# Two transformer layers: relative-position and differential attention with routed experts

A Trainium2 kernel in Tile, and a series of changes to it. Each change is traced through the code, then its result is given.

The kernel runs eight `Sequence` objects, two layers times four batches, each cut into 16 attention steps (four head groups times four pairs of token tiles) whose key blocks are the numbered `slots` of one long schedule. `at` places planned work in a slot's list, and `after` appends follow-up work while a slot is being traced. TensorE writes scores, transposes and projections into PSUM banks of `ps_s`, `ps_t` and `ps_o`; VectorE and ScalarE empty them; GpSimd does much of the elementwise work and the indirect DMAs; most plain DMAs are issued on `nc.sync`. Layer-1 experts sort token rows into `xsd`, run gathered weights over tiles of 128 rows, store to `ysd` and pick the rows back. Dependencies follow the order in which accesses are traced, and the pools limit how many tiles of a tag are live.

## The inputs

The reference program's inputs, by name, type and shape:

~~~text
L0_attn_x: float32 [4, 1024, 128]
L0_attn_Wq: float32 [128, 128]
L0_attn_bq: float32 [128]
L0_attn_Wk: float32 [128, 128]
L0_attn_bk: float32 [128]
L0_attn_Wv: float32 [128, 128]
L0_attn_bv: float32 [128]
L0_attn_Wo: float32 [128, 128]
L0_attn_bo: float32 [128]
L0_attn_rel_table: float32 [255, 8]
L0_ffn_gate_w: float32 [128, 8]
L0_ffn_gate_b: float32 [8]
L0_ffn_expert_w: float32 [8, 128, 128]
L0_ffn_expert_b: float32 [8, 128]
L1_attn_Wq: float32 [128, 128]
L1_attn_Wk: float32 [128, 128]
L1_attn_Wv: float32 [128, 128]
L1_attn_Wo: float32 [128, 128]
L1_attn_lq1: float32 [8]
L1_attn_lk1: float32 [8]
L1_attn_lq2: float32 [8]
L1_attn_lk2: float32 [8]
L1_ffn_router_w: float32 [8, 128]
L1_ffn_w1: float32 [8, 256, 128]
L1_ffn_b1: float32 [8, 256]
L1_ffn_w2: float32 [8, 128, 256]
L1_ffn_b2: float32 [8, 128]
~~~

## The kernel

This version passes the check below. Parts that the changes do not touch are left out, as marked.

~~~python
import math
from contextlib import ExitStack
import concourse.bass as bass
import concourse.tile as tile
from concourse import mybir
from concourse._compat import with_exitstack
from concourse.masks import make_identity
F32 = mybir.dt.float32
BF16 = mybir.dt.bfloat16
I32 = mybir.dt.int32
U32 = mybir.dt.uint32
AF = mybir.ActivationFunctionType
ALU = mybir.AluOpType
AX = mybir.AxisListType
P = 128
NB = 4
NT = 8
S = NT * P
NH = 16
HD = 8
HG = 4
NG = NH // HG
NQ = 4
NE = 8
FF = 256
EPS = 1e-5
LAMBDA_INIT = 0.8 - 0.6 * math.exp(-0.3 * 6)
FMAX = 3.4028234663852886e38
FLOOR = -3.4028232635611926e38
MASK = -3.0e38
GW = 512
BW = 3 * P
NS = 72
NR = 75
VW = P + NE
PT = 2 * NT + NE - 1
TRASH = PT * P
WR = 4 * P + 2
QP = 5
@with_exitstack
def tile_two_layers(ctx: ExitStack, tc: tile.TileContext, a: dict, out: bass.AP):
    nc = tc.nc
    keep = ctx.enter_context(tc.tile_pool(name="keep", bufs=1))
    kept = ctx.enter_context(tc.tile_pool(name="kept", bufs=1, space=bass.MemoryType.DRAM))
    x1d = [kept.tile([P, NT, P], F32, tag=f"x1d{b}", name=f"x1d{b}") for b in range(NB)]
    g1d = [kept.tile([P, NT, P], F32, tag=f"g1d{b}", name=f"g1d{b}") for b in range(NB)]
    flag = keep.tile([1, 1], I32, tag="flag", name="flag")
# ... lines 48 to 53 left out
def both_layers(ctx, tc, a, out, x1d, g1d, flag):
    nc = tc.nc
    const = ctx.enter_context(tc.tile_pool(name="const", bufs=1))
    one = ctx.enter_context(tc.tile_pool(name="one", bufs=1))
    two = ctx.enter_context(tc.tile_pool(name="two", bufs=2))
    three = ctx.enter_context(tc.tile_pool(name="three", bufs=3))
    four = ctx.enter_context(tc.tile_pool(name="four", bufs=4))
    six = ctx.enter_context(tc.tile_pool(name="six", bufs=6))
    dram = ctx.enter_context(tc.tile_pool(name="dram", bufs=2, space=bass.MemoryType.DRAM))
    dconst = ctx.enter_context(tc.tile_pool(name="dconst", bufs=1, space=bass.MemoryType.DRAM))
    ps_t = ctx.enter_context(tc.tile_pool(name="ps_t", bufs=2, space=bass.MemoryType.PSUM))
    ps_s = ctx.enter_context(tc.tile_pool(name="ps_s", bufs=3, space=bass.MemoryType.PSUM))
    ps_o = ctx.enter_context(tc.tile_pool(name="ps_o", bufs=1, space=bass.MemoryType.PSUM))
    def bank():
        return ps_s.tile([P, 512], F32, tag="s", name="bank")
    def small(shape, tag, dtype=F32):
        return two.tile(shape, dtype, tag=tag, name=tag)
    def big(name, shape=(P, NT, P), dtype=F32):
        return four.tile(list(shape), dtype, tag="big", name=name)
    def over(t, shape):
        return t.unsqueeze(2).to_broadcast(shape)
    ident = const.tile([P, P], F32, tag="ident", name="ident")
    make_identity(nc, ident)
    identb = const.tile([P, P], BF16, tag="identb", name="identb")
    nc.vector.tensor_copy(identb, ident)
    def load(shape, tag, src, pool=None):
        t = (pool or const).tile(shape, F32, tag=tag, name=tag)
        nc.scalar.dma_start(t, src)
        return t
    def transposed(dst, srcs, act=False):
        for k in range(0, len(srcs), 4):
            part = srcs[k : k + 4]
            ps = bank()
            for m, src in enumerate(part):
                nc.tensor.transpose(ps[:, m * P : (m + 1) * P], src, ident)
            (nc.scalar.copy if act else nc.vector.tensor_copy)(
                dst[:, k : k + len(part), :],
                ps[:, : len(part) * P].rearrange("p (m f) -> p m f", f=P),
            )
    def column(name):
        return load([P, 1], name, a[name].rearrange("(p o) -> p o", o=1))
    def spread(name, n):
        return load([P, n], name, a[name].partition_broadcast(P))
# ... lines 97 to 104 left out
    for pre in ("L0_attn_", "L1_attn_"):
        nat = two.tile([P, 4, P], F32, tag="part", name="wnat")
        for m, w in enumerate(("Wq", "Wk", "Wv", "Wo")):
            nc.sync.dma_start(nat[:, m, :], a[pre + w])
        wt = const.tile([P, 4, P], F32, tag=pre + "wt", name=pre + "wt")
        transposed(wt, [nat[:, m, :] for m in range(4)])
        layers.append(wt)
        wv = const.tile([P, VW], F32, tag=pre + "wv", name=pre + "wv")
# ... lines 113 to 122 left out
    ones = const.tile([P, 1], F32, tag="ones", name="ones")
    nc.vector.memset(ones, 1.0)
    size = const.tile([P, 2 * NB], F32, tag="size", name="size")
    order = const.tile([P, NE], F32, tag="order", name="order")
# ... lines 127 to 133 left out
    def triangle(tag, pattern, channel):
        wide = one.tile([P, P], F32, tag="wide", name="wide")
# ... lines 136 to 145 left out
        t = const.tile([P, P], BF16, tag=tag, name=tag)
# ... lines 147 to 150 left out
    onesb = const.tile([P, P], BF16, tag="onesb", name="onesb")
    nc.gpsimd.memset(onesb, 1.0)
    before = const.tile([P, P], BF16, tag="before", name="before")
    up_to = const.tile([P, NE, NE], F32, tag="up_to", name="up_to")
    nc.gpsimd.memset(up_to, 1.0)
    tiles_at = const.tile([P, PT], F32, tag="tiles_at", name="tiles_at")
    own_row = const.tile([P, 1], F32, tag="own_row", name="own_row")
# ... lines 158 to 178 left out
    rel = const.tile([P, 256], F32, tag="rel", name="rel")
    bias_l = const.tile([P, 1], F32, tag="bias_l", name="bias_l")
    bias_r = const.tile([P, 1], F32, tag="bias_r", name="bias_r")
    fs = const.tile([NS, 256], BF16, tag="fs", name="fs")
    def position_table():
        flip = one.tile([P, P], F32, tag="wide", name="flip")
# ... lines 185 to 195 left out
        for n, at, nat in tables:
            rep = one.tile([n, NH, HD], F32, tag=f"relrep{at}", name="relrep")
# ... lines 198 to 209 left out
    def position_pieces():
        own = one.tile([NS, 3], F32, tag="own", name="own")
# ... lines 212 to 214 left out
        diff = one.tile([P, 4, P], F32, tag="wn", name="diff")[:NS, 0:2, :]
        diff = diff.rearrange("p m f -> p (m f)")
        nc.vector.tensor_scalar(diff, rel[:NS, :], rel[:NS, 0:1], None, ALU.subtract)
        for y in range(3):
            piece = three.tile([NS, 256], BF16, tag="fpiece", name="fpiece")
# ... lines 220 to 230 left out
    lam = const.tile([P, 1], F32, tag="lam", name="lam")
    lv = [spread(f"L1_attn_{v}", HD) for v in ("lq1", "lk1", "lq2", "lk2")]
    wd = dconst.tile([NE * P, WR], F32, tag="wd", name="wd")
    raw = {}
    def load_expert(e):
        raw[e] = nat = one.tile([P, 4, P], F32, tag="wn", name="w1n")
        nc.sync.dma_start(
            nat[:, 0:2, :], a["L1_ffn_w1"][e].rearrange("(c p) h -> p c h", p=P)
        )
        nc.sync.dma_start(nat[:, 2:4, :], a["L1_ffn_w2"][e].rearrange("h (c f) -> h c f", f=P))
    def turn_expert(e):
        nat = raw.pop(e)
        t = two.tile([P, 4, P], F32, tag="part", name="w1t")
        transposed(t, [nat[:, m, :] for m in range(4)])
        def store():
            nc.sync.dma_start(wd[e * P : (e + 1) * P, : 4 * P], t.rearrange("p m f -> p (m f)"))
        after(1, store)
    def layer1_smalls():
# ... lines 249 to 251 left out
        b1t = one.tile([P, 2 * NE], F32, tag="b1t", name="b1t")
# ... lines 253 to 256 left out
        dots = one.tile([P, 2], F32, tag="dots", name="dots")
# ... lines 258 to 261 left out
        ex = one.tile([P, 2], F32, tag="lexp", name="lexp")
# ... lines 263 to 266 left out
    for m in range(2):
        pair = []
        for side in "lr":
            t = const.tile([P, HG, S], BF16, tag=f"ks{side}{m}", name=f"ks{side}{m}")
# ... lines 271 to 273 left out
    for m in range(2):
        t = const.tile([P, HG, GW], F32, tag=f"pos{m}", name=f"pos{m}")
        pos_tiles.append(t)
    skews = []
    for m in range(3):
        t = dconst.tile([P, HG, GW], F32, tag=f"skew{m}", name=f"skew{m}")
        skews.append(t)
    o_ps = ps_o.tile([P, 512], F32, tag="o", name="o")
    nc.vector.memset(o_ps, 0.0)
    turns = {"ks": 0, "pos": 0, "skew": 0, "weights": 0, "picked": 0}
    xnd = [dconst.tile([S, P], F32, tag=f"xnd{m}", name=f"xnd{m}") for m in range(2)]
    xsd = [dconst.tile([TRASH + P, P], F32, tag=f"xsd{m}", name=f"xsd{m}") for m in range(2)]
    ysd = [dconst.tile([TRASH + P, P], F32, tag=f"ysd{m}", name=f"ysd{m}") for m in range(2)]
# ... lines 287 to 294 left out
    def after(n, f):
        if clock[0] is None or n == 0:
            f()
        else:
            todo.setdefault(clock[0] + n, []).append(f)
    def constant_parts():
        row = big("row", (NR - NS, S), BF16)
        nc.vector.memset(row, 1.0)
        for pair in stacks:
            for t in pair:
                full = [NR - NS, HG, S]
                nc.scalar.dma_start(t[NS:NR], row.unsqueeze(1).to_broadcast(full))
        for t in pos_tiles:
            nc.gpsimd.memset(t[:, :, BW:], 0.0)
        for t in skews:
            nc.scalar.dma_start(t[:, :, 0:P], pos_tiles[0][:, :, BW:])
    def zero_pairs():
        zero = pos_tiles[0][:, 0:1, BW:].to_broadcast([P, PT + 1, P])
        for t in xsd:
            nc.scalar.dma_start(t.rearrange("(n p) d -> p n d", p=P), zero)
        for t in ysd:
            nc.scalar.dma_start(t[TRASH:], pos_tiles[0][:, 0, BW:])
    def turn(what, tiles):
        turns[what] += 1
        return tiles[(turns[what] - 1) % len(tiles)]
    class Sequence:
        def __init__(self, layer, b):
            self.layer, self.b, self.projected = layer, b, {}
    class Step:
        def __init__(self, q, g, t):
            self.q, self.g, self.t = q, g, t
            n = NT if q.layer == 0 else 2 * t + 2
            blocks = list(range(n))
            if q.layer == 0:
                blocks.sort(key=lambda j: (j not in (2 * t, 2 * t + 1), abs(2 * j - 4 * t - 1) > 3))
            self.blocks = blocks
            self.pos, self.sp, self.mx = {}, {}, None
    def load_x(q):
        if q.layer == 0 and q.b == 0:
            q.x = x0
            return
        q.x = big("x")
        nc.sync.dma_start(q.x, source(q))
    def source(q):
        if q.layer == 0:
            return a["L0_attn_x"][q.b].rearrange("(n p) d -> p n d", p=P)
        return x1d[q.b]
    def inverse_root(r, v, n, pool=nc.gpsimd):
        pool.tensor_scalar(v, v, 1.0 / n, EPS, ALU.mult, ALU.add)
        n = v.shape[1]
        finite = one.tile([P, 64], F32, tag="finite", name="finite")[:, :n]
        pool.tensor_scalar(finite, v, FMAX, None, ALU.is_le)
        pool.tensor_scalar(v, v, FMAX, None, ALU.min)
        half = one.tile([P, 64], I32, tag="halved", name="halved")[:, :n]
        t = one.tile([P, 64], F32, tag="newton", name="newton")[:, :n]
        def guess():
            nc.vector.tensor_scalar(half, v.bitcast(I32), 1, None, ALU.logical_shift_right)
            nc.vector.tensor_scalar(
                r.bitcast(I32), half, -1.0, float(0x5F3759DF), ALU.mult, ALU.add
            )
        def refine():
            for _ in range(3):
                pool.tensor_tensor(t, r, r, ALU.mult)
                pool.tensor_tensor(t, t, v, ALU.mult)
                pool.tensor_scalar(t, t, -0.5, 1.5, ALU.mult, ALU.add)
                pool.tensor_tensor(r, r, t, ALU.mult)
            pool.tensor_tensor(r, r, finite, ALU.mult)
        after(4, guess)
        after(5, refine)
    def layernorm(q, square=nc.gpsimd):
        x, full = q.x, [P, NT, P]
        mean, var, rstd = (small([P, NT], t) for t in ("mean", "var", "rstd"))
        q.xn = xn = big("xn")
        sq = big("sq")
        def centre():
            nc.vector.tensor_scalar(mean, mean, 1.0 / P, None, ALU.mult)
            nc.vector.tensor_tensor(xn, x, over(mean, full), ALU.subtract)
        nc.vector.tensor_reduce(mean, x, AX.X, ALU.add)
        after(1, centre)
        after(2, lambda: square.tensor_tensor(sq, xn, xn, ALU.mult))
        after(5, lambda: nc.vector.tensor_reduce(var, sq, AX.X, ALU.add))
        after(6, lambda: inverse_root(rstd, var, P))
        after(13, lambda: nc.vector.tensor_tensor(xn, xn, over(rstd, full), ALU.mult))
        if q.layer == 1:
            q.xnd = xnd[q.b % 2].rearrange("(n p) d -> p n d", p=P)
            after(14, lambda: nc.sync.dma_start(q.xnd, xn))
    def transpose_xn(q, k):
        if k == 0:
            q.xnT = two.tile([P, NT, P], F32, tag="xnT", name="xnT")
        half = range(4 * k, 4 * k + 4)
        transposed(q.xnT[:, 4 * k : 4 * k + 4, :], [q.xn[:, n, :] for n in half])
    def project(q, which, k):
        wt = layers[q.layer]
        flat = q.xnT.rearrange("p n t -> p (n t)")
        if k == 0:
            dsts = [big("QT" if which == 0 else "KT", (P, S))]
            if q.layer == 0 and which == 1:
                dsts.append(big("KR", (P, S)))
            q.projected[which] = dsts
        dsts = q.projected[which]
        cols = slice(k * 512, (k + 1) * 512)
        ps = bank()
        nc.tensor.matmul(ps, lhsT=wt[:, which, :], rhs=flat[:, cols], start=True, stop=True)
        if which == 0 and q.layer == 0:
            nc.vector.tensor_scalar(dsts[0][:, cols], ps, bq, HD**-0.5, ALU.add, ALU.mult)
        elif which == 0:
            nc.scalar.activation(dsts[0][:, cols], ps, AF.Copy, scale=HD**-0.5)
        elif q.layer == 0:
            nc.vector.tensor_scalar(dsts[0][:, cols], ps, bias_l, None, ALU.add)
            nc.vector.tensor_scalar(dsts[1][:, cols], ps, bias_r, None, ALU.add)
        else:
            nc.scalar.copy(dsts[0][:, cols], ps)
    def values_of(q, blocks):
        wide, n = (HD + 1, NH) if q.layer == 0 else (2 * HD + 1, NH // 2)
        if blocks[0] == 0:
            va = two.tile([P, NT, NH * (HD + 1)], F32, tag="va", name="va")
            q.va = va[:, :, : n * wide].rearrange("p j (h w) -> p j h w", w=wide)
            nc.gpsimd.memset(q.va[:, :, :, 0:1], 1.0)
            q.lg = small([P, NT, NE], "lg")
        ps = bank()
        for m, k in enumerate(blocks):
            nc.tensor.matmul(
                ps[:, m * VW : (m + 1) * VW],
                lhsT=q.xnT[:, k, :],
                rhs=wvs[q.layer],
                start=True,
                stop=True,
            )
        for m, k in enumerate(blocks):
            part = ps[:, m * VW : m * VW + P].rearrange("p (h d) -> p h d", h=n)
            dst = q.va[:, k, :, 1:]
            if q.layer == 0:
                bias = bv.rearrange("p (h d) -> p h d", h=n)
                nc.vector.tensor_tensor(dst, part, bias, ALU.add)
            else:
                nc.vector.tensor_copy(dst, part)
        raw = ps[:, : len(blocks) * VW].rearrange("p (m w) -> p m w", w=VW)[:, :, P:]
        dst = q.lg[:, blocks[0] : blocks[-1] + 1, :]
        if q.layer == 0:
            full = [P, len(blocks), NE]
            nc.vector.tensor_tensor(dst, raw, gate_b.unsqueeze(1).to_broadcast(full), ALU.add)
        else:
            nc.vector.tensor_copy(dst, raw)
    def sizes(q, which, x):
        nc.scalar.activation(
            big("squares", (P, S)),
            x,
            AF.Square,
            accum_out=size[:, 2 * q.b + which : 2 * q.b + which + 1],
        )
    def split(q, which, engines=((nc.gpsimd.tensor_copy, nc.gpsimd),) * 2, width=S):
        if which == 0:
            q.qd = dram.tile([NH * QP * HD, S], BF16, tag="qd", name="qd")
            work = [(q.projected[0][0], q.qd, QP)]
        else:
            q.kd = [
                dram.tile([NH * 3 * HD, S], BF16, tag=f"kd{m}", name=f"kd{m}")
# ... lines 452 to 455 left out
        for (x, d, n), (copy, engine) in zip(work, engines):
            if q.layer == 1:
                after(slot, lambda x=x: sizes(q, which, x))
            view = d.rearrange("(h y d) t -> h y d t", y=n, d=HD)
            for lo in range(0, S, width):
                cols = slice(lo, lo + width)
                state = {"src": x[:, cols]}
                def piece(y, view=view[..., cols], n=n, state=state, copy=copy):
                    t = four.tile([P, S], BF16, tag="piece", name=f"piece{y}")
                    state["piece"] = t = t[:, :width]
                    copy(t, state["src"])
                    def store():
                        for at in range(y, n, 3):
                            nc.sync.dma_start(view[:, at], t)
                    after(2 + q.layer, store)
                def remainder(state=state, engine=engine):
                    if "rest" not in state:
                        state["rest"] = big("rest", (P, S))[:, :width]
                    engine.tensor_tensor(state["rest"], state["src"], state["piece"], ALU.subtract)
                    state["src"] = state["rest"]
                for y in range(3):
# ... lines 477 to 481 left out
    def first_max(lg, tag):
        full = [P, NT, NE]
        mx, first = small([P, NT], tag + "mx"), small([P, NT], tag + "first")
        at, hot = one.tile(full, F32, tag="r_at", name="r_at"), small(full, tag + "hot")
        orders = order.unsqueeze(1).to_broadcast(full)
        work = [
            lambda: nc.vector.tensor_reduce(mx, lg, AX.X, ALU.max),
            lambda: nc.vector.tensor_tensor(at, lg, over(mx, full), ALU.is_equal),
            lambda: nc.vector.tensor_tensor(at, at, orders, ALU.mult),
            lambda: nc.vector.tensor_reduce(first, at, AX.X, ALU.min),
            lambda: nc.vector.tensor_tensor(hot, orders, over(first, full), ALU.is_equal),
        ]
        return mx, hot, work
    def route(q):
# ... lines 496 to 499 left out
        if q.layer == 1:
            rest = one.tile(full, F32, tag="rest8", name="rest8")
# ... lines 502 to 522 left out
    def pair_rows(q, hot1, hot2):
        full = [P, NT, NE]
        tiny = lambda shape, tag, dtype=F32: one.tile(shape, dtype, tag=tag, name=tag)
# ... lines 526 to 589 left out
    def turn_route(q, k):
        if k == 0:
            q.wT = one.tile([NE, S], F32, tag="wT", name="wT")
        ps = bank()
        for m in range(4):
            nc.tensor.transpose(ps[:NE, m * P : (m + 1) * P], q.w[:, 4 * k + m, :], ident)
        nc.vector.tensor_copy(q.wT[:, k * 512 : (k + 1) * 512], ps[:NE, :])
    def expert_bias(q, k):
        if k == 0:
            q.g = two.tile([P, NT, P], F32, tag="g", name="g")
# ... lines 600 to 612 left out
    def experts0(q, n, k):
# ... lines 614 to 621 left out
        part = two.tile([P, 4, P], F32, tag="part", name="part")
# ... lines 623 to 628 left out
        def add():
            nc.gpsimd.tensor_tensor(part[:, 0:2], part[:, 0:2], part[:, 2:4], ALU.add)
            for m in range(2):
                nc.gpsimd.tensor_tensor(q.g[:, n, :], q.g[:, n, :], part[:, m], ALU.add)
        after(1, add)
    def gather(dst, src, rows):
        nc.gpsimd.indirect_dma_start(
            out=dst,
            out_offset=None,
            in_=src,
            in_offset=bass.IndirectOffsetOnAxis(ap=rows, axis=0),
            bounds_check=src.shape[0] - 1,
            oob_is_err=False,
        )
    def load_tokens(q, k):
        q.again = one.tile([P, 4, P], F32, tag="wn", name="again")
        nc.sync.dma_start(q.again, q.xnd[:, 4 * k : 4 * k + 4, :])
    def sort_tokens(q, n, m):
        to = xsd[q.b % 2]
        nc.gpsimd.indirect_dma_start(
            out=to,
            out_offset=bass.IndirectOffsetOnAxis(ap=q.rows[m][:, n : n + 1], axis=0),
            in_=q.again[:, n % 4, :],
            in_offset=None,
            bounds_check=to.shape[0] - 1,
            oob_is_err=False,
        )
    def tiles_of(k):
        return range(4 * k, min(4 * k + 4, PT))
    def load_weights(q, n):
        q.weights[n] = turn("weights", weight_tiles)
        gather(q.weights[n], wd, q.weight_rows[:, n : n + 1])
    def load_pairs(q, r):
        q.pairs[r] = two.tile([P, 12, P], F32, tag="rows", name="pairs")
        view = xsd[q.b % 2].rearrange("(n p) d -> p n d", p=P)
        nc.sync.dma_start(q.pairs[r], view[:, 12 * r : 12 * r + 12, :])
    def turn_pairs(q, k):
        at, n = 4 * (k % 3), len(tiles_of(k))
        t = q.pairs[k // 3][:, at : at + n, :]
        transposed(t, [t[:, m, :] for m in range(n)], True)
    def hidden(q, k):
        x = q.pairs[k // 3]
        ps = ps_t.tile([P, 4, 2, P], F32, tag="st", name="hid_ps")
        q.hid[k] = h = four.tile([P, 4, 2, P], F32, tag="sp", name="hid")
        both = [(m, n, c) for m, n in enumerate(tiles_of(k)) for c in range(2)]
        for m, n, c in both:
            nc.tensor.matmul(
                ps[:, m, c, :],
                lhsT=q.weights[n][:, c * P : (c + 1) * P],
                rhs=x[:, n % 12, :],
                start=True,
                stop=True,
            )
        for m, n, c in both:
            bias = q.weights[n][:, 4 * P + c : 4 * P + c + 1]
            nc.scalar.activation(h[:, m, c, :], ps[:, m, c, :], AF.Gelu, bias=bias)
    def results(q, k):
        h = q.hid.pop(k)
        ps = bank()
        n = len(tiles_of(k))
        for m, at in enumerate(tiles_of(k)):
            for c in range(2):
                nc.tensor.matmul(
                    ps[:, m * P : (m + 1) * P],
                    lhsT=h[:, m, c, :],
                    rhs=q.weights[at][:, (2 + c) * P : (3 + c) * P],
                    start=(c == 0),
                    stop=(c == 1),
                )
        y = two.tile([P, 4, P], F32, tag="part", name="y_sb")
        nc.vector.tensor_copy(y[:, :n, :], ps[:, : n * P].rearrange("p (m f) -> p m f", f=P))
        view = ysd[q.b % 2].rearrange("(n p) d -> p n d", p=P)
        after(1, lambda: nc.sync.dma_start(view[:, 4 * k : 4 * k + n, :], y[:, :n, :]))
    def pick(q, n, m):
        y = turn("picked", picked_tiles)
        gather(y, ysd[q.b % 2], q.rows[m][:, n : n + 1])
        p = (q.p1, q.p2)[m][:, n : n + 1]
        g = q.g[:, n, :]
        after(5, lambda: nc.vector.scalar_tensor_tensor(g, y, p, g, ALU.mult, ALU.add))
    def gate(q):
        t = big("tanh")
        nc.scalar.activation(t, q.g, AF.Tanh, scale=0.5)
        after(1, lambda: nc.gpsimd.tensor_tensor(t, t, q.g, ALU.mult))
        after(2, lambda: nc.gpsimd.tensor_tensor(q.g, q.g, t, ALU.add))
        if q.layer == 1:
            after(5, lambda: nc.sync.dma_start(g1d[q.b], q.g))
    def load_keys(q, g):
        q.ks[g] = turn("ks", stacks)
        n = 0
        for t, d in zip(q.ks[g], q.kd):
            view = d.rearrange("(h r) t -> r h t", r=3 * HD)[:, g * HG : (g + 1) * HG, :]
            for s in range(3):
                after(n, lambda t=t, s=s, v=view: nc.sync.dma_start(t[24 * s : 24 * s + 24], v))
                n += 1
    def load_queries(st):
        q, g, t = st.q, st.g, st.t
        st.qs = six.tile([NR, HG, 2 * P], BF16, tag="qs", name="qs")
        view = q.qd.rearrange("(h r) t -> r h t", r=QP * HD)
        def rows(s):
            nc.sync.dma_start(
                st.qs[24 * s : 24 * s + 24],
                view[8 * s : 8 * s + 24, g * HG : (g + 1) * HG, t * 2 * P : (t + 1) * 2 * P],
            )
        for s in range(3):
            after(s, lambda s=s: rows(s))
    def first_key(i):
        return min(max(i - 1, 0), NT - 3)
    def position_rows(st, m, k):
        if k == 0:
            st.pos[m] = two.tile([P, HG, BW], F32, tag="rows", name="rows")
# ... lines 739 to 811 left out
    def score(ps, st, m, j, keys, lo, hi, start=True, stop=True):
        nc.tensor.matmul(
            ps,
            lhsT=st.qs[:NS, j, m * P : (m + 1) * P],
            rhs=keys[:NS, j, lo * P : hi * P],
            start=start,
            stop=stop,
        )
    def near0(st, m, j, lo, extra):
        left, right = st.q.ks[st.g]
        if j == 0:
            st.sp[m] = four.tile([P, HG * BW + P], F32, tag="sp", name="sp")
        ps = ps_s.tile([P, 512], F32, tag="s", name="s")
# ... lines 825 to 836 left out
    def far0(st, m, j, runs):
        ps = ps_s.tile([P, 512], F32, tag="s", name="s")
        at = 0
        for keys, run in zip(st.q.ks[st.g], runs):
            if run:
                n = len(run) * P
                score(ps[:, at : at + n], st, m, j, keys, run[0], run[-1] + 1)
                at += n
        nc.vector.tensor_reduce(largest(st)[:, m, j, 1:2], ps, AX.X, ALU.max)
    def masked(ps, mask, opens):
        nc.tensor.matmul(
            ps,
            lhsT=identb,
            rhs=mask.unsqueeze(1).to_broadcast([P, ps.shape[1], P]),
            start=opens,
            stop=not opens,
        )
    def causal1(st, m, heads, lo, wide, slot, n):
# ... lines 855 to 857 left out
        ps = ps_s.tile([P, 512], F32, tag="s", name="s")
# ... lines 859 to 872 left out
    def largest(st):
        if st.mx is None:
            ns = 2 if st.q.layer == 0 or st.t >= 2 else 1
            st.mx = four.tile([P, 2, HG, ns], F32, tag="mx", name="mx")
        return st.mx
    def maxima(st, m):
        if m == 0:
            st.nm = four.tile([P, 2, HG], F32, tag="nm", name="nm")
        nc.vector.tensor_reduce(st.nm[:, m], largest(st)[:, m], AX.X, ALU.max, negate=True)
    def lower(st, m, j):
        i = 2 * st.t + m
        lo = (max(i - 1, 0) - first_key(i)) * P
        hi = (min(i + 2, NT) - first_key(i)) * P
        cols = st.sp[m][:, j * BW + lo : j * BW + hi]
        nc.scalar.activation(cols, cols, AF.Identity, bias=st.nm[:, m, j : j + 1])
    def split_maxima(st):
        st.m3 = four.tile([P, 2, 3, HG], BF16, tag="m3", name="m3")
        rest = four.tile([P, 2, HG], F32, tag="mrest", name="mrest")
        src = st.nm
        for y in range(3):
            nc.vector.tensor_copy(st.m3[:, :, y, :], src)
            if y < 2:
                nc.vector.tensor_tensor(rest, src, st.m3[:, :, y, :], ALU.subtract)
                src = rest
    def spread_maxima(st):
        ps = ps_s.tile([P, 512], F32, tag="s", name="turned_m")
# ... lines 899 to 909 left out
    def turned_scores(st, jb):
        q, t = st.q, st.t
        keys = q.ks[st.g]
        ps = ps_t.tile([P, HG, 2 * P], F32, tag="st", name="st")
        skip = P if q.layer and jb == 2 * t + 1 else 0
        def direct(j, side, lo, hi, start=True, stop=True):
            nc.tensor.matmul(
                ps[:, j, lo * P : hi * P],
                lhsT=keys[side][:NR, j, jb * P : (jb + 1) * P],
                rhs=st.qs[:, j, lo * P : hi * P],
                start=start,
                stop=stop,
            )
# ... lines 923 to 950 left out
        eT = three.tile([P, HG, 2 * P], F32, tag="eT", name="eT")
# ... lines 952 to 966 left out
    def take_sums(st):
        st.os = two.tile([P, 2 * P], F32, tag="os", name="os")
        nc.vector.tensor_copy(st.os, o_ps[:, : 2 * P])
    def finish_step(st):
        q, g, t = st.q, st.g, st.t
        if g == 0 and t == 0:
            q.o = two.tile([P, NT, P], F32, tag="o_tok", name="o_tok")
        ps = ps_s.tile([P, 512], F32, tag="s", name="turned")
        for m in range(2):
            nc.tensor.transpose(
                ps[:, m * P : (m + 1) * P], st.os[:, m * P : (m + 1) * P], ident
            )
        rows = ps[:, : 2 * P].rearrange("p (m j w) -> p m j w", m=2, w=32)
        rinv = small([P, 2, HG], "rinv")
        nc.vector.reciprocal(rinv, rows[:, :, :, 0])
        o = q.o[:, 2 * t : 2 * t + 2, g * 32 : (g + 1) * 32]
        if q.layer == 0:
            nc.vector.tensor_tensor(
                o.rearrange("p m (j d) -> p m j d", d=HD),
                rows[:, :, :, 1 : 1 + HD],
                rinv.unsqueeze(3).to_broadcast([P, 2, HG, HD]),
                ALU.mult,
            )
            return
        second = rinv.rearrange("p m (h two) -> p m h two", two=2)[:, :, :, 1]
        nc.vector.tensor_scalar(second, second, lam, None, ALU.mult)
        both = three.tile([P, 2, HG, 2 * HD], F32, tag="both", name="both")
        nc.vector.tensor_tensor(
            both,
            rows[:, :, :, 1 : 1 + 2 * HD],
            rinv.unsqueeze(3).to_broadcast([P, 2, HG, 2 * HD]),
            ALU.mult,
        )
        halves = both.rearrange("p m (h two) d -> p m h two d", two=2)
        def first_less_second():
            for m in range(2):
                nc.gpsimd.tensor_tensor(
                    o[:, m].rearrange("p (h d) -> p h d", d=2 * HD),
                    halves[:, m, :, 0, :],
                    halves[:, m, :, 1, :],
                    ALU.subtract,
                )
        after(1, first_less_second)
    def norm_heads(q, groups, engine=nc.gpsimd):
        lo, n = groups[0] * 32, len(groups) * HG // 2
        rows = q.o[:, :, lo : lo + 16 * n].rearrange("p i (h d) -> p i h d", d=2 * HD)
        full = [P, NT, n, 2 * HD]
        sq = big("sq1")[:, :, : 16 * n].rearrange("p i (h d) -> p i h d", d=2 * HD)
        engine.tensor_tensor(sq, rows, rows, ALU.mult)
        ms, rms = (small([P, NT * NH // 2], t)[:, : NT * n] for t in ("ms", "rms"))
        by_head = [t.rearrange("p (i h) -> p i h", h=n) for t in (ms, rms)]
        many = by_head[1].unsqueeze(3).to_broadcast(full)
        after(4, lambda: nc.vector.tensor_reduce(by_head[0], sq, AX.X, ALU.add))
        after(5, lambda: inverse_root(rms, ms, 2 * HD, engine))
        after(11, lambda: engine.tensor_scalar(rms, rms, 1.0 - LAMBDA_INIT, None, ALU.mult))
        after(14, lambda: nc.vector.tensor_tensor(rows, rows, many, ALU.mult))
    def turn_o(q, k):
        if k == 0:
            q.oT = big("oT")
            q.xr = big("xr")
            nc.sync.dma_start(q.xr, source(q))
        half = range(4 * k, 4 * k + 4)
        transposed(q.oT[:, 4 * k : 4 * k + 4, :], [q.o[:, n, :] for n in half])
    def output(q, k):
        ps = bank()
        for m in range(4):
            nc.tensor.matmul(
                ps[:, m * P : (m + 1) * P],
                lhsT=q.oT[:, 4 * k + m, :],
                rhs=layers[q.layer][:, 3, :],
                start=True,
                stop=True,
            )
        half = slice(4 * k, 4 * k + 4)
        s = two.tile([P, 4, P], F32, tag="part", name="s_sb")
        part = ps.rearrange("p (m f) -> p m f", f=P)
        if q.layer == 0:
            nc.vector.tensor_tensor(s, part, bo.unsqueeze(1).to_broadcast([P, 4, P]), ALU.add)
        else:
            nc.vector.tensor_tensor(s, part, q.g[:, half, :], ALU.mult)
        def residual():
            engine = nc.vector if q is seqs[-1] else nc.gpsimd
            if q.layer == 0:
                engine.tensor_tensor(s, s, q.g[:, half, :], ALU.mult)
            engine.tensor_tensor(s, s, q.xr[:, half, :], ALU.add)
        def store():
            if q.layer == 0:
                nc.sync.dma_start(x1d[q.b][:, half, :], s)
            else:
                to = out[q.b, k * 512 : (k + 1) * 512, :]
                nc.sync.dma_start(to.rearrange("(n p) d -> p n d", p=P), s)
        after(1, residual)
        after(3, store)
    seqs = [Sequence(layer, b) for layer in range(2) for b in range(NB)]
    steps, begin, slots = [], [], []
    for q in seqs:
        q.ks, q.hid, q.pairs, q.weights = {}, {}, {}, {}
        q.first = len(slots)
        for g in range(NG):
            for t in range(NQ):
                st = Step(q, g, t)
                steps.append(st)
                begin.append(len(slots))
                slots += [(st, jb) for jb in st.blocks]
        q.last = len(slots)
    early = []
    def at(slot, f, where=None):
        slot = math.floor(slot)
        if slot < 0:
            early.append((slot, len(early), f))
        else:
            (todo if where is None else where).setdefault(slot, []).append(f)
    LEAD = {0: 5, 1: 7}
    RATE = {0: 2.0, 1: 2.0}
    due = float(len(slots))
    job_slots = []
    for n in reversed(range(len(steps))):
# ... lines 1084 to 1086 left out
        for k in reversed(range(len(jobs))):
            due = min(due - 1 / RATE[st.q.layer], begin[n] - LEAD[st.q.layer])
            times.append(due)
        job_slots.append((n, jobs, times[::-1]))
    for n, jobs, times in reversed(job_slots):
        st = steps[n]
        q = st.q
        first = times[0]
        if st.t == 0:
            free = begin[n - NQ] + 1 if n >= 2 * NQ else -len(slots)
            at(max(first - 14, free), lambda st=st: load_keys(st.q, st.g))
        at(first - (8 if q.layer else 18), lambda st=st: load_queries(st))
        if q.layer == 0:
            for m in range(2):
                need = times[8 * m]
# ... lines 1102 to 1115 left out
        s = math.floor(times[-1]) + 3
        at(s, lambda st=st: spread_maxima(st), urgent)
    def prepare(q):
        work = [(lambda: load_x(q), False), (lambda: layernorm(q), False)]
        work += [(lambda k=k: transpose_xn(q, k), True) for k in range(2)]
        for which in range(2):
            work += [(lambda w=which, k=k: project(q, w, k), True) for k in range(2)]
            work.append((lambda w=which: split(q, w), False))
        for blocks in (range(0, 3), range(3, 6), range(6, 8)):
            work.append((lambda blocks=blocks: values_of(q, blocks), True))
        return work
    def gates(q):
        work = [(lambda: route(q), False)]
        work += [(lambda k=k: turn_route(q, k), True) for k in range(2)]
        work += [(lambda k=k: expert_bias(q, k), True) for k in range(2)]
        if q.layer == 0:
            work += [
                (lambda n=n, k=k: experts0(q, n, k), True) for n in range(NT) for k in range(2)
            ]
        return work + [(lambda: gate(q), False)]
    def spread_over(lo, hi, work):
        free = [s for s in range(lo, hi) if s not in taken]
        n = sum(uses for _, uses in work)
        k = 0
        places = []
        for f, uses in work:
            s = free[min(len(free) * k // n, len(free) - 1)]
            at(s, f)
            places.append(s)
            if uses:
                taken.add(s)
                k += 1
        return places
# ... lines 1149 to 1152 left out
    for f, _ in first[2:6]:
        f()
    on_two = (nc.scalar.copy, nc.vector)
    split(seqs[0], 0, (on_two,), S // 2)
    for f, _ in first[7:9]:
# ... lines 1158 to 1164 left out
    for k, q in enumerate(seqs):
        if q is seqs[-1]:
            at(q.last - 16, lambda q=q: norm_heads(q, range(NG - 1)))
            at(q.last + 3, lambda q=q: norm_heads(q, [NG - 1], nc.vector))
        elif q.layer:
            at(q.last + 3, lambda q=q: norm_heads(q, range(NG)))
        tail = [(lambda q=q, m=m: turn_o(q, m), True) for m in range(2)]
        tail += [(lambda q=q, m=m: output(q, m), True) for m in range(2)]
        spread_over(q.last + (18 if q.layer else 9), q.last + (27 if q.layer else 28), tail)
    def sorted_experts(q):
        first = q.first
        for k in range(2):
            at(first - 17 + 11 * k, lambda k=k: load_tokens(q, k))
            for n in range(8):
                slot = first - 14 + 11 * k + n
                at(slot, lambda n=4 * k + n // 2, m=n % 2: sort_tokens(q, n, m))
        for r, start in ((0, first + 3), (1, first + 20)):
            for n in range(12 * r, min(12 * r + 12, PT)):
                at(start + n % 12, lambda n=n: load_weights(q, n))
            at(start + 5, lambda r=r: load_pairs(q, r))
            spread_over(
                start + 8,
                start + 15,
                [(lambda k=3 * r + m: turn_pairs(q, k), True) for m in range(3)],
            )
            bursts[start + 15] = lambda more, r=r: expert_burst(q, 3 * r, more)
            urgent.setdefault(start + 17, []).append(lambda k=3 * r + 2: results(q, k))
        for n in range(2 * NT):
            at(first + 42 + n, lambda n=n: pick(q, n // 2, n % 2))
        at(first + 42 + 2 * NT + 6, lambda: gate(q))
    def expert_burst(q, k, more):
        more = list(more)
        def some(n):
            for _ in range(min(n, len(more))):
                more.pop(0)()
        hidden(q, k)
        some(2)
        hidden(q, k + 1)
        some(2)
        results(q, k)
        hidden(q, k + 2)
        some(2)
        results(q, k + 1)
        some(len(more))
    for k, q in enumerate(seqs):
# ... lines 1210 to 1276 left out
    total = one.tile([1, 1], F32, tag="total", name="total")
# ... lines 1278 to 1280 left out
def guarded_layer1(ctx, tc, a, out, x1d, g1d):
    nc = tc.nc
    one = ctx.enter_context(tc.tile_pool(name="g_one", bufs=1))
    two = ctx.enter_context(tc.tile_pool(name="g_two", bufs=2))
    three = ctx.enter_context(tc.tile_pool(name="g_three", bufs=3))
    ps_sc = ctx.enter_context(tc.tile_pool(name="g_sc", bufs=2, space=bass.MemoryType.PSUM))
    ps_1 = ctx.enter_context(tc.tile_pool(name="g_1", bufs=3, space=bass.MemoryType.PSUM))
    ps_o = ctx.enter_context(tc.tile_pool(name="g_o", bufs=1, space=bass.MemoryType.PSUM))
    def bank():
        return ps_1.tile([P, 512], F32, tag="g_bank", name="g_bank")
    def keep(shape, tag):
        return one.tile(shape, F32, tag="g_" + tag, name="g_" + tag)
    def pair(shape, tag):
        return two.tile(shape, F32, tag="g_" + tag, name="g_" + tag)
    def over(t, shape):
        return t.unsqueeze(2).to_broadcast(shape)
    ident = keep([P, P], "ident")
    make_identity(nc, ident)
    eps = keep([P, 1], "eps")
    nc.vector.memset(eps, EPS)
    def transposed(dst, srcs):
        for k in range(0, len(srcs), 4):
            part = srcs[k : k + 4]
            ps = bank()
            for m, src in enumerate(part):
                nc.tensor.transpose(ps[:, m * P : (m + 1) * P], src, ident)
            nc.vector.tensor_copy(
                dst[:, k : k + len(part), :],
                ps[:, : len(part) * P].rearrange("p (m f) -> p m f", f=P),
            )
# ... lines 1311 to 1328 left out
    for b in range(NB):
# ... lines 1330 to 1350 left out
        QT, KT = keep([P, S], "QT"), keep([P, S], "KT")
# ... lines 1352 to 1359 left out
        V = keep(full, "V")
# ... lines 1361 to 1374 left out
        for i in range(NT):
            n = (i + 1) * P
            rs = pair([P, NH], "rs")
            o_ps = ps_o.tile([P, 2 * P], F32, tag="g_o", name="g_o")
            for h in range(NH):
# ... lines 1380 to 1387 left out
                sc = ps_sc.tile([P, S], F32, tag="g_sc", name="g_sc")
# ... lines 1389 to 1393 left out
                parts = three.tile([P, 2, S], F32, tag="g_parts", name="g_parts")
# ... lines 1395 to 1481 left out
_INS = [
# ... lines 1483 to 1488 left out
_OUTS = [((NB, S, P), "float32")]
def kernel(**inputs):
# ... lines 1491 to 1497 left out
    for name in _INS:
        v = _np.ascontiguousarray(inputs[name])
        arrays[f"in_{name}_dram"] = v
        args[name] = nc.dram_tensor(
# ... lines 1502 to 1504 left out
    out = nc.dram_tensor(
# ... lines 1506 to 1512 left out
~~~

## The check

Each version is built for the chip and then run in the instruction-level simulator with its race detector on. The run must end, and the outputs must be finite and agree with the reference within bounds. A version can fail by a data race (a PSUM bank conflict among them), a semaphore race, a deadlock, NaN or inf, wrong values, a read of memory that it has not written, or a refusal by the build. The simulator fills memory that was never written with NaN and refuses most reads of bytes that still belong to an earlier tile. Tile gives a tile its slot at its first write; tiles of one tag take their slots in the order in which the code first writes them, while other ready work may be reordered; a deadlock over slots is found when the kernel is built.

## Change 1, to the kernel above

~~~diff
--- before.py
+++ after.py
@@ -359,8 +359,8 @@
                 pool.tensor_scalar(t, t, -0.5, 1.5, ALU.mult, ALU.add)
                 pool.tensor_tensor(r, r, t, ALU.mult)
             pool.tensor_tensor(r, r, finite, ALU.mult)
-        after(4, guess)
-        after(5, refine)
+        after(2, guess)
+        after(3, refine)
     def layernorm(q, square=nc.gpsimd):
         x, full = q.x, [P, NT, P]
         mean, var, rstd = (small([P, NT], t) for t in ("mean", "var", "rstd"))
@@ -371,9 +371,12 @@
             nc.vector.tensor_tensor(xn, x, over(mean, full), ALU.subtract)
         nc.vector.tensor_reduce(mean, x, AX.X, ALU.add)
         after(1, centre)
-        after(2, lambda: square.tensor_tensor(sq, xn, xn, ALU.mult))
+        if q.layer:
+            after(2, lambda: nc.scalar.activation(sq, xn, AF.Square))
+        else:
+            after(2, lambda: square.tensor_tensor(sq, xn, xn, ALU.mult))
         after(5, lambda: nc.vector.tensor_reduce(var, sq, AX.X, ALU.add))
-        after(6, lambda: inverse_root(rstd, var, P))
+        after(6, lambda: inverse_root(rstd, var, P, nc.vector if q.layer else nc.gpsimd))
         after(13, lambda: nc.vector.tensor_tensor(xn, xn, over(rstd, full), ALU.mult))
         if q.layer == 1:
             q.xnd = xnd[q.b % 2].rearrange("(n p) d -> p n d", p=P)
@@ -675,7 +678,7 @@
             nc.tensor.matmul(
                 ps[:, m, c, :],
                 lhsT=q.weights[n][:, c * P : (c + 1) * P],
-                rhs=x[:, n % 12, :],
+                rhs=x[:, 4 + m, :],
                 start=True,
                 stop=True,
             )
@@ -990,7 +993,7 @@
             return
         second = rinv.rearrange("p m (h two) -> p m h two", two=2)[:, :, :, 1]
         nc.vector.tensor_scalar(second, second, lam, None, ALU.mult)
-        both = three.tile([P, 2, HG, 2 * HD], F32, tag="both", name="both")
+        both = small([P, 2, HG, 2 * HD], "both")
         nc.vector.tensor_tensor(
             both,
             rows[:, :, :, 1 : 1 + 2 * HD],
@@ -1007,19 +1010,19 @@
                     ALU.subtract,
                 )
         after(1, first_less_second)
-    def norm_heads(q, groups, engine=nc.gpsimd):
+    def norm_heads(q, groups):
         lo, n = groups[0] * 32, len(groups) * HG // 2
         rows = q.o[:, :, lo : lo + 16 * n].rearrange("p i (h d) -> p i h d", d=2 * HD)
         full = [P, NT, n, 2 * HD]
         sq = big("sq1")[:, :, : 16 * n].rearrange("p i (h d) -> p i h d", d=2 * HD)
-        engine.tensor_tensor(sq, rows, rows, ALU.mult)
+        nc.scalar.activation(sq, rows, AF.Square)
         ms, rms = (small([P, NT * NH // 2], t)[:, : NT * n] for t in ("ms", "rms"))
         by_head = [t.rearrange("p (i h) -> p i h", h=n) for t in (ms, rms)]
         many = by_head[1].unsqueeze(3).to_broadcast(full)
-        after(4, lambda: nc.vector.tensor_reduce(by_head[0], sq, AX.X, ALU.add))
-        after(5, lambda: inverse_root(rms, ms, 2 * HD, engine))
-        after(11, lambda: engine.tensor_scalar(rms, rms, 1.0 - LAMBDA_INIT, None, ALU.mult))
-        after(14, lambda: nc.vector.tensor_tensor(rows, rows, many, ALU.mult))
+        after(2, lambda: nc.vector.tensor_reduce(by_head[0], sq, AX.X, ALU.add))
+        after(3, lambda: inverse_root(rms, ms, 2 * HD, nc.vector))
+        after(7, lambda: nc.vector.tensor_scalar(rms, rms, 1.0 - LAMBDA_INIT, None, ALU.mult))
+        after(8, lambda: nc.vector.tensor_tensor(rows, rows, many, ALU.mult))
     def turn_o(q, k):
         if k == 0:
             q.oT = big("oT")
@@ -1165,9 +1168,9 @@
     for k, q in enumerate(seqs):
         if q is seqs[-1]:
             at(q.last - 16, lambda q=q: norm_heads(q, range(NG - 1)))
-            at(q.last + 3, lambda q=q: norm_heads(q, [NG - 1], nc.vector))
+            at(q.last + 3, lambda q=q: norm_heads(q, [NG - 1]))
         elif q.layer:
-            at(q.last + 3, lambda q=q: norm_heads(q, range(NG)))
+            at(q.last + 8, lambda q=q: norm_heads(q, range(NG)))
         tail = [(lambda q=q, m=m: turn_o(q, m), True) for m in range(2)]
         tail += [(lambda q=q, m=m: output(q, m), True) for m in range(2)]
         spread_over(q.last + (18 if q.layer else 9), q.last + (27 if q.layer else 28), tail)
@@ -1178,7 +1181,7 @@
             for n in range(8):
                 slot = first - 14 + 11 * k + n
                 at(slot, lambda n=4 * k + n // 2, m=n % 2: sort_tokens(q, n, m))
-        for r, start in ((0, first + 3), (1, first + 20)):
+        for r, start in ((0, first + 9), (1, first + 26)):
             for n in range(12 * r, min(12 * r + 12, PT)):
                 at(start + n % 12, lambda n=n: load_weights(q, n))
             at(start + 5, lambda r=r: load_pairs(q, r))
@@ -1190,8 +1193,8 @@
             bursts[start + 15] = lambda more, r=r: expert_burst(q, 3 * r, more)
             urgent.setdefault(start + 17, []).append(lambda k=3 * r + 2: results(q, k))
         for n in range(2 * NT):
-            at(first + 42 + n, lambda n=n: pick(q, n // 2, n % 2))
-        at(first + 42 + 2 * NT + 6, lambda: gate(q))
+            at(first + 49 + n, lambda n=n: pick(q, n // 2, n % 2))
+        at(first + 49 + 2 * NT + 10, lambda: gate(q))
     def expert_burst(q, k, more):
         more = list(more)
         def some(n):
~~~

The change moves layer-1 squares to ScalarE and inverse roots to VectorE, shifts several slots, puts `both` in a two-slot pool, and indexes `hidden`'s `rhs` by `4 + m`. Two things are to be checked: whether `x[:, 4 + m, :]` is the block of pairs belonging to tile `n` for every `k`, and whether `norm_heads` has scaled `q.o` before `turn_o` reads it.

`tiles_of(k)` gives the tile numbers `4 * k + m`, and `x` is `q.pairs[k // 3]`, whose 12 blocks hold tiles `12 * r` to `12 * r + 11`. Tile `n` therefore lies in block `n % 12`, which is `4 * (k % 3) + m`. The new `rhs` reads block `4 + m` for every `k`. That is the right block for k = 1 and 4 only. For k = 0, tiles 0 to 3 apply `q.weights[0]` to `q.weights[3]` to the rows of tiles 4 to 7. Of the `PT` = 23 tiles, 8 are right and 15 are wrong.

`norm_heads` starts at `q.last + 8`. Its reduction follows 2 slots later, `inverse_root` 3, `guess` 5, `refine` 6, the scaling of `rms` 7 and the multiply of `rows` 8, at `q.last + 16`. In the last sequence that is `q.last + 11`. `turn_o` starts no earlier than `q.last + 18`, so `q.o` is scaled first.

The 15 wrong tiles are finite but belong to other tokens. `results` stores them at tile `n`'s rows of `ysd`, and `pick` adds them to `q.g` as the token's own expert output. The output is wrong.

Verdict: it gives wrong values.

Result: the version gave wrong values.

~~~text
output 0 (4, 1024, 128): relative error 5.922e-02 (under 2e-2 is asked for); farthest at (1, 388, 88): -1.205372929573059 for 0.3804212212562561
~~~

## Change 2, to the kernel above

~~~diff
--- before.py
+++ after.py
@@ -658,14 +658,17 @@
     def load_weights(q, n):
         q.weights[n] = turn("weights", weight_tiles)
         gather(q.weights[n], wd, q.weight_rows[:, n : n + 1])
-    def load_pairs(q, r):
-        q.pairs[r] = two.tile([P, 12, P], F32, tag="rows", name="pairs")
+    def load_pairs(q, k):
+        if k % 3 == 0:
+            q.pairs[k // 3] = two.tile([P, 12, P], F32, tag="rows", name="pairs")
+        q.raw[k] = two.tile([P, 4, P], F32, tag="part", name="raw_pairs")
         view = xsd[q.b % 2].rearrange("(n p) d -> p n d", p=P)
-        nc.sync.dma_start(q.pairs[r], view[:, 12 * r : 12 * r + 12, :])
+        nc.sync.dma_start(q.raw[k], view[:, 4 * k : 4 * k + 4, :])
     def turn_pairs(q, k):
-        at, n = 4 * (k % 3), len(tiles_of(k))
-        t = q.pairs[k // 3][:, at : at + n, :]
-        transposed(t, [t[:, m, :] for m in range(n)], True)
+        raw, n = q.raw.pop(k), len(tiles_of(k))
+        at = 4 * (k % 3)
+        dst = q.pairs[k // 3][:, at : at + n, :]
+        transposed(dst, [raw[:, m, :] for m in range(n)], True)
     def hidden(q, k):
         x = q.pairs[k // 3]
         ps = ps_t.tile([P, 4, 2, P], F32, tag="st", name="hid_ps")
@@ -1060,7 +1063,7 @@
     seqs = [Sequence(layer, b) for layer in range(2) for b in range(NB)]
     steps, begin, slots = [], [], []
     for q in seqs:
-        q.ks, q.hid, q.pairs, q.weights = {}, {}, {}, {}
+        q.ks, q.hid, q.pairs, q.raw, q.weights = {}, {}, {}, {}, {}
         q.first = len(slots)
         for g in range(NG):
             for t in range(NQ):
@@ -1181,14 +1184,15 @@
         for r, start in ((0, first + 3), (1, first + 20)):
             for n in range(12 * r, min(12 * r + 12, PT)):
                 at(start + n % 12, lambda n=n: load_weights(q, n))
-            at(start + 5, lambda r=r: load_pairs(q, r))
-            spread_over(
-                start + 8,
-                start + 15,
-                [(lambda k=3 * r + m: turn_pairs(q, k), True) for m in range(3)],
-            )
+            for m in range(3):
+                at(start + 5 + 2 * m, lambda k=3 * r + m: load_pairs(q, k))
+                spread_over(
+                    start + 8 + 2 * m,
+                    start + 11 + 2 * m,
+                    [(lambda k=3 * r + m: turn_pairs(q, k), True)],
+                )
             bursts[start + 15] = lambda more, r=r: expert_burst(q, 3 * r, more)
-            urgent.setdefault(start + 17, []).append(lambda k=3 * r + 2: results(q, k))
+            urgent.setdefault(start + 16, []).append(lambda k=3 * r + 2: results(q, k))
         for n in range(2 * NT):
             at(first + 42 + n, lambda n=n: pick(q, n // 2, n % 2))
         at(first + 42 + 2 * NT + 6, lambda: gate(q))
~~~

The change loads the sorted pairs in three `raw_pairs` pieces under tag "part", transposes each into the `pairs` tile in its own three-slot window, and runs the third `results` one slot earlier. Two things are to be checked: whether the two "part" slots are released in time for all their users, and whether `spread_over` places each `turn_pairs` between its `load_pairs` and `expert_burst`.

Pool `two` has two "part" slots, shared by `raw_pairs`, `y_sb`, `s_sb` and the other tiles of that tag. When one layer-1 sequence follows another, its `first` is the earlier one's `q.last`. The earlier tail puts four jobs into the nine slots from `q.last + 18`, at 18, 20, 22 and 24, so `output` runs at 22 and 24. `after(3, store)` puts the two `s_sb` stores at 25 and 27. Round r = 1 has `start` = `first + 20`, so its first `load_pairs` is also at 25. `at` listed it during planning; `after` appended the store while slot 22 ran. The load is traced first.

Each `turn_pairs` window opens at `start + 8 + 2 * m`, three slots after its load, and the last window ends at `start + 14`, before the burst at `start + 15`. That order holds.

At slot 25 both "part" slots belong to `s_sb`, and the `raw_pairs` load waits on `nc.sync`. The Trainium skill's page "DMA: Bandwidth & Descriptors" says that the wait happens on the issuing sequencer before dispatch. Both releasing stores stand behind that load on `nc.sync`, so neither slot is freed and the circle closes.

Verdict: it deadlocks.

Result: the version deadlocked.

~~~text
DeadlockException: Deadlock detected!
Tile raw_pairs_20314 (needed by I-20315, InstDMACopy from kernel.py::666) is waiting for a slot of tag 'part' of pool 'two' (bufs=2); all of that tag's slots are held by s_sb_20212, s_sb_20286.
If the tiles on a line above must be live at the same time, raise bufs= for their tag or give some of them another tag.
  line 1512, in kernel: with _tile.TileContext(nc) as tc:
~~~

## Change 3, to the kernel above

~~~diff
--- before.py
+++ after.py
@@ -374,10 +374,10 @@
         after(2, lambda: square.tensor_tensor(sq, xn, xn, ALU.mult))
         after(5, lambda: nc.vector.tensor_reduce(var, sq, AX.X, ALU.add))
         after(6, lambda: inverse_root(rstd, var, P))
-        after(13, lambda: nc.vector.tensor_tensor(xn, xn, over(rstd, full), ALU.mult))
+        after(11, lambda: nc.vector.tensor_tensor(xn, xn, over(rstd, full), ALU.mult))
         if q.layer == 1:
             q.xnd = xnd[q.b % 2].rearrange("(n p) d -> p n d", p=P)
-            after(14, lambda: nc.sync.dma_start(q.xnd, xn))
+            after(12, lambda: nc.sync.dma_start(q.xnd, xn))
     def transpose_xn(q, k):
         if k == 0:
             q.xnT = two.tile([P, NT, P], F32, tag="xnT", name="xnT")
@@ -398,7 +398,7 @@
         if which == 0 and q.layer == 0:
             nc.vector.tensor_scalar(dsts[0][:, cols], ps, bq, HD**-0.5, ALU.add, ALU.mult)
         elif which == 0:
-            nc.scalar.activation(dsts[0][:, cols], ps, AF.Copy, scale=HD**-0.5)
+            nc.vector.tensor_scalar(dsts[0][:, cols], ps, HD**-0.5, None, ALU.mult)
         elif q.layer == 0:
             nc.vector.tensor_scalar(dsts[0][:, cols], ps, bias_l, None, ALU.add)
             nc.vector.tensor_scalar(dsts[1][:, cols], ps, bias_r, None, ALU.add)
~~~

The change issues the final `layernorm` multiply and the `xnd` store two slots earlier, and scales the layer-1 queries on VectorE instead of ScalarE. Two things are to be checked: whether `refine` has finished `rstd` in trace order before the multiply of `xn` reads it, and whether `QT` receives the same scaled values in full before `sizes` and `split` read it.

Let `layernorm` run at slot L. It appends `inverse_root` to L+6 and, in the same call, the multiply of `xn` to L+11. When `inverse_root` runs at L+6, it appends `guess` with `after(4, guess)` to L+10 and `refine` with `after(5, refine)` to L+11. `after` appends to the slot's list, so at L+11 the multiply, put there at slot L, stands in front of `refine`, put there at L+6.

The multiply therefore reads `rstd` as `guess` left it: the estimate from `0x5F3759DF`, before any of the three Newton rounds and before the factor `finite`. Dependencies follow trace order, so `refine` becomes a later writer that waits for this read. The store to `xnd` at L+12 copies the same badly scaled rows.

For `QT`, VectorE multiplies the fp32 bank by `HD**-0.5`, the factor that ScalarE applied, over columns 0 to 511 and 512 to 1023. `prepare` lists `split` after both calls, so this place holds.

Every `layernorm` that runs inside the slot schedule uses an unrefined inverse root. Projections, gate logits and expert inputs are all scaled wrongly, and the output is finite but wrong.

Verdict: it gives wrong values.

Result: the version gave wrong values.

~~~text
output 0 (4, 1024, 128): relative error 1.067e-01 (under 2e-2 is asked for); farthest at (3, 101, 31): 8.974742889404297 for -2.6608598232269287
~~~

## Change 4, to the kernel above

~~~diff
--- before.py
+++ after.py
@@ -1095,7 +1095,7 @@
         if st.t == 0:
             free = begin[n - NQ] + 1 if n >= 2 * NQ else -len(slots)
             at(max(first - 14, free), lambda st=st: load_keys(st.q, st.g))
-        at(first - (8 if q.layer else 18), lambda st=st: load_queries(st))
+        at(first - (10 if q.layer else 18), lambda st=st: load_queries(st))
         if q.layer == 0:
             for m in range(2):
                 need = times[8 * m]
@@ -1170,7 +1170,7 @@
             at(q.last + 3, lambda q=q: norm_heads(q, range(NG)))
         tail = [(lambda q=q, m=m: turn_o(q, m), True) for m in range(2)]
         tail += [(lambda q=q, m=m: output(q, m), True) for m in range(2)]
-        spread_over(q.last + (18 if q.layer else 9), q.last + (27 if q.layer else 28), tail)
+        spread_over(q.last + (16 if q.layer else 9), q.last + (25 if q.layer else 28), tail)
     def sorted_experts(q):
         first = q.first
         for k in range(2):
~~~

The change issues layer-1 `load_queries` two slots earlier and moves the layer-1 window for `turn_o` and `output` two slots earlier. Two things are to be checked: whether the six "qs" slots suffice for the earlier loads without a deadlock, and whether the last multiply of `norm_heads` on `q.o` is traced before `turn_o` transposes those rows.

Pool `six` gives tag "qs" six slots, one tile per step, written by the three `rows(s)` DMAs and read by that step's `score` and `turned_scores`. A load without a free slot waits, and the matmuls that read `st.qs` wait for its DMAs. The earlier lead moves when rows are copied; it does not change which rows are copied.

In layer 1 `norm_heads` runs at `q.last + 3`. Its reduction is at `q.last + 7`, `inverse_root` at +8, `guess` at +12, `refine` at +13, the scaling of `rms` at +14, and `after(14, ...)` puts the multiply of `rows` at `q.last + 17`. The tail's window is now `q.last + 16` to `q.last + 24`, nine slots for four jobs, at indices 0, 2, 4 and 6. `turn_o(q, 0)` lands on `q.last + 16`, `turn_o(q, 1)` on +18.

The first call transposes `q.o[:, 0:4, :]`, tokens 0 to 511, one slot before the multiply is traced. The multiply becomes a later writer that waits for those reads, so `q.oT` keeps head outputs without their RMS scaling; in the last sequence this concerns head group 3 only. `output(q, 0)` carries them through the weights into `out`, and the values are wrong.

Verdict: it gives wrong values.

Result: the version gave wrong values.

~~~text
output 0 (4, 1024, 128): relative error 4.193e-01 (under 2e-2 is asked for); farthest at (2, 1, 38): 42.17351531982422 for 3.8698434829711914
~~~

## Change 5, to the kernel above

~~~diff
--- before.py
+++ after.py
@@ -1188,7 +1188,7 @@
                 [(lambda k=3 * r + m: turn_pairs(q, k), True) for m in range(3)],
             )
             bursts[start + 15] = lambda more, r=r: expert_burst(q, 3 * r, more)
-            urgent.setdefault(start + 17, []).append(lambda k=3 * r + 2: results(q, k))
+            urgent.setdefault(start + 16, []).append(lambda k=3 * r + 2: results(q, k))
         for n in range(2 * NT):
             at(first + 42 + n, lambda n=n: pick(q, n // 2, n % 2))
         at(first + 42 + 2 * NT + 6, lambda: gate(q))
~~~

The change runs the `results` call for the third group of each expert round one slot after `expert_burst` instead of two. Two things are to be checked: whether `hidden` has filled `q.hid[3 * r + 2]` before that `results` call is traced, and whether the third `y_sb` can obtain one of the two "part" slots given when the earlier stores to `ysd` are issued.

At slot `start + 15`, `expert_burst` calls `hidden(q, k)`, `hidden(q, k + 1)`, `results(q, k)`, `hidden(q, k + 2)` and `results(q, k + 1)`, with `k` = `3 * r`. The third `hidden` sets `q.hid[3 * r + 2]` and traces its Gelu writes in that slot. The moved `results` runs at `start + 16`, so its `q.hid.pop(k)` finds the tile, and its matmuls wait for the traced writes.

The burst writes two `y_sb` tiles, which hold both "part" slots when no `s_sb` holds one. Their stores come by `after(1, ...)` at `start + 16`. The third `y_sb` is first written in that slot by `nc.vector.tensor_copy` and in that case waits for the first tile's store. That store is on `nc.sync` and reads only the first tile, whose own copy is traced at `start + 15`. The waiting write and the releasing store thus sit in different instruction streams, and the store reads nothing that the third tile produces. Whichever is traced first inside the slot, the slot comes free and the copy proceeds.

The third store moves to `start + 17`. For r = 0 that is `first + 20`, ahead of the `s_sb` that an earlier layer-1 tail first writes at `first + 22`. For r = 1 that is `first + 37`, still ahead of the first `pick` at `first + 42`, so `ysd` is complete when it is read.

Verdict: it passes the check.

Result: the version passed the check.
